# A change to a kernel

A Trainium2 kernel in raw Bass. Each change is traced through the code before it is run; then its result is given, and at the end why.

## The reference

~~~python
import numpy as np
import jax
import jax.numpy as jnp
def _softmax(x, axis=-1):
    return jax.nn.softmax(x, axis=axis)
def _gelu(x):
    return jax.nn.gelu(x, approximate=True)
def _silu(x):
    return jax.nn.silu(x)
def _sigmoid(x):
    return jax.nn.sigmoid(x)
def _layernorm(x, axis=-1, eps=1e-05):
    m = jnp.mean(x, axis=axis, keepdims=True)
    v = jnp.var(x, axis=axis, keepdims=True)
    return (x - m) / jnp.sqrt(v + eps)
def _scatter_add(tgt, idx, src, axis=0):
    return tgt.at[idx].add(src)
def _segment_sum(src, seg, n):
    return jax.ops.segment_sum(src, seg, n)
kernel_name = 'mk_prb_d1_jaxref_r2_d10c29'
def setup_inputs(seed: int=0):
    np.random.seed(seed)
    _w = jnp.asarray
    def _L0_attn_setup():
        import jax, jax.numpy as jnp
        import numpy as np
        B, S, D, H = (4, 1024, 512, 16)
        HD = D // H
        key = jax.random.key(seed)
        ks = jax.random.split(key, 5)
        s = 1.0 / np.sqrt(D)
        return {'x': jax.random.normal(ks[0], (B, S, D), dtype=jnp.float32), 'W_attn': jax.random.normal(ks[1], (D, 3 * D), dtype=jnp.float32) * s, 'b_attn': jnp.zeros((3 * D,), dtype=jnp.float32), 'W_proj': jax.random.normal(ks[2], (D, D), dtype=jnp.float32) * s, 'b_proj': jnp.zeros((D,), dtype=jnp.float32)}
    _L0_attn_in = _L0_attn_setup()
    def _L0_ffn_setup():
        import jax, jax.numpy as jnp
        import numpy as np
        BLOCK = 16
        _GRID = jnp.array([0.0, 0.5, 1.0, 1.5, 2.0, 3.0, 4.0, 6.0], dtype=jnp.float32)
        _MID = jnp.array([0.25, 0.75, 1.25, 1.75, 2.5, 3.5, 5.0], dtype=jnp.float32)
        def fp4_quant_dequant(x):
            shape = x.shape
            xb = x.reshape(shape[:-1] + (shape[-1] // BLOCK, BLOCK))
            scale = jnp.max(jnp.abs(xb), axis=-1, keepdims=True) / 6.0
            scale = jnp.maximum(scale, jnp.float32(1e-12))
            xn = xb / scale
            idx = jnp.searchsorted(_MID, jnp.abs(xn))
            q = _GRID[idx] * jnp.sign(xn) * scale
            return q.reshape(shape)
        def fp4_linear(x, w):
            xq = fp4_quant_dequant(x)
            wq = fp4_quant_dequant(w)
            return jnp.einsum('bsk,nk->bsn', xq, wq)
        key = jax.random.key(seed)
        k1, k2, k3, k4 = jax.random.split(key, 4)
        H, I = (512, 1408)
        x = jax.random.normal(k1, (4, 2048, H), dtype=jnp.float32)
        w_gate = jax.random.normal(k2, (I, H), dtype=jnp.float32) * 0.02
        w_up = jax.random.normal(k3, (I, H), dtype=jnp.float32) * 0.02
        w_down = jax.random.normal(k4, (H, I), dtype=jnp.float32) * 0.02
        return {'x': x, 'w_gate': w_gate, 'w_up': w_up, 'w_down': w_down}
    _L0_ffn_in = _L0_ffn_setup()
    _d = {'L0_attn_x': _L0_attn_in['x'], 'L0_attn_W_attn': _L0_attn_in['W_attn'], 'L0_attn_b_attn': _L0_attn_in['b_attn'], 'L0_attn_W_proj': _L0_attn_in['W_proj'], 'L0_attn_b_proj': _L0_attn_in['b_proj'], 'L0_ffn_w_gate': _L0_ffn_in['w_gate'], 'L0_ffn_w_up': _L0_ffn_in['w_up'], 'L0_ffn_w_down': _L0_ffn_in['w_down']}
    _x0 = _d['L0_attn_x']
    _d['L0_attn_x'] = jax.random.normal(jax.random.fold_in(jax.random.key(seed), 1), (8, 1024, 512), dtype=_x0.dtype)
    del _x0
    return _d
def reference(L0_attn_x, L0_attn_W_attn, L0_attn_b_attn, L0_attn_W_proj, L0_attn_b_proj, L0_ffn_w_gate, L0_ffn_w_up, L0_ffn_w_down):
    def _L0_attn_ref(x, W_attn, b_attn, W_proj, b_proj):
        import jax, jax.numpy as jnp
        import numpy as np
        B, S, D, H = (4, 1024, 512, 16)
        HD = D // H
        Bx, Sx, Dx = x.shape
        qkv = x @ W_attn + b_attn
        q, k, v = jnp.split(qkv, 3, axis=-1)
        q = q.reshape(Bx, Sx, H, HD).transpose(0, 2, 1, 3)
        k = k.reshape(Bx, Sx, H, HD).transpose(0, 2, 1, 3)
        v = v.reshape(Bx, Sx, H, HD).transpose(0, 2, 1, 3)
        att = jnp.einsum('bhqd,bhkd->bhqk', q, k) * HD ** (-0.5)
        causal = jnp.tril(jnp.ones((Sx, Sx), dtype=bool))
        att = jnp.where(causal[None, None], att, -jnp.inf)
        att = jax.nn.softmax(att, axis=-1)
        y = jnp.einsum('bhqk,bhkd->bhqd', att, v)
        y = y.transpose(0, 2, 1, 3).reshape(Bx, Sx, Dx)
        return y @ W_proj + b_proj
    def _L0_ffn_ref(x, w_gate, w_up, w_down):
        import jax, jax.numpy as jnp
        import numpy as np
        BLOCK = 16
        _GRID = jnp.array([0.0, 0.5, 1.0, 1.5, 2.0, 3.0, 4.0, 6.0], dtype=jnp.float32)
        _MID = jnp.array([0.25, 0.75, 1.25, 1.75, 2.5, 3.5, 5.0], dtype=jnp.float32)
        def fp4_quant_dequant(x):
            shape = x.shape
            xb = x.reshape(shape[:-1] + (shape[-1] // BLOCK, BLOCK))
            scale = jnp.max(jnp.abs(xb), axis=-1, keepdims=True) / 6.0
            scale = jnp.maximum(scale, jnp.float32(1e-12))
            xn = xb / scale
            idx = jnp.searchsorted(_MID, jnp.abs(xn))
            q = _GRID[idx] * jnp.sign(xn) * scale
            return q.reshape(shape)
        def fp4_linear(x, w):
            xq = fp4_quant_dequant(x)
            wq = fp4_quant_dequant(w)
            return jnp.einsum('bsk,nk->bsn', xq, wq)
        gate = fp4_linear(x, w_gate)
        y = fp4_linear(x, w_up)
        h = jax.nn.silu(gate) * y
        return fp4_linear(h, w_down)
    x = L0_attn_x
    xn = _layernorm(x, axis=-1)
    x = x + _L0_attn_ref(xn, L0_attn_W_attn, L0_attn_b_attn, L0_attn_W_proj, L0_attn_b_proj) + _L0_ffn_ref(xn, L0_ffn_w_gate, L0_ffn_w_up, L0_ffn_w_down)
    return x
_drawn_inputs = setup_inputs
def setup_inputs(seed=0):
    import zlib
    import numpy as np
    out = dict(_drawn_inputs(seed))
    spreads = {'L0_attn_b_attn': (0.0, 0.1), 'L0_attn_b_proj': (0.0, 0.1)}
    factors = {}
    for name, (base, spread) in spreads.items():
        noise = np.random.default_rng([zlib.crc32(name.encode()), seed]).standard_normal(out[name].shape)
        drawn = base * np.exp(spread * noise) if base else spread * noise
        out[name] = jnp.asarray(drawn.astype(out[name].dtype))
    for name, factor in factors.items():
        out[name] = (out[name] * factor).astype(out[name].dtype)
    return out
~~~

## The kernel

This version passes the check below. Parts that the changes do not touch are left out, as marked.

~~~python
from contextlib import ExitStack
import concourse.bass as bass
from concourse import mybir
P = 128
ALU = mybir.AluOpType
ACT = mybir.ActivationFunctionType
AX = mybir.AxisListType
F32 = mybir.dt.float32
F32R = mybir.dt.float32r
BF16 = mybir.dt.bfloat16
HEADS = 16
EPS = 1e-5
# ... lines 13 to 17 left out
class Memory:
    def __init__(self, nc):
        self.nc, self.top, self.start = nc, -(-nc.sbuf_base // 32) * 32, {}
    def after(self, name, shape, dt=F32):
        self.start[name] = self.top
        size = 4 if dt in (F32, F32R) else 2
        for n in shape[1:]:
            size *= n
        self.top += -(-size // 32) * 32
        return self.nc.alloc_sbuf_tensor_at(name, shape, dt, offset=self.start[name])
    def over(self, name, shape, dt, below, skip=0):
        return self.nc.alloc_sbuf_tensor_at(name, shape, dt, offset=self.start[below] + skip)
# ... lines 30 to 36 stand in the diff
    ST = S // P
    HG = P // HD
    G = HEADS // HG
    PAIRS = HEADS // 2
    HP = 2 * HD
    QC = 512
    NQ = S // QC
    PER = QC // P
    NQK = 2 * G * NQ
# ... lines 46 to 50 left out
    NPARTS = sum(len(parts) for parts in PARTS)
    PART0 = [sum(len(parts) for parts in PARTS[:kt]) for kt in range(ST + 1)]
# ... lines 53 to 55 left out
    for kt in range(RINGED - 1):
        PT0[kt] = 2 * P * sum(ST - k for k in range(kt))
    PT0[RINGED - 1] = PT0[1]
    PT_COLS = 2 * P * sum(ST - k for k in range(RINGED - 1))
    TAIL0 = {kt: 2 * P * sum(ST - k for k in range(RINGED, kt)) for kt in range(RINGED, ST)}
    TAIL = 2 * P * sum(ST - k for k in range(RINGED, ST))
# ... lines 62 to 65 left out
    SUMS = sum(summed(p) for p in range(PAIRS))
    TILES = 2 * ST
    TILE = [(h, q) for h in range(2) for t in range(ST // 2) for q in (ST // 2 + t, ST // 2 - 1 - t)]
    SHARE = [2, 3, 3, 2, 2, 2, 2, 0]
    M_UNIT = 2
    EARLY = TILES - sum(SHARE[:M_UNIT + 1])
    DEN_UNIT = 1
    Y_UNIT = ST - 1
    def beside(p, u):
        first = TILES + EARLY + p * TILES + sum(SHARE[:u])
        return [divmod(n, TILES) for n in range(first, first + SHARE[u]) if n < PAIRS * TILES]
    AHEAD = 2 * NQ
    QK = [(g, r, c) for c in range(NQ) for g in range(AHEAD // 2) for r in range(2)]
# ... lines 79 to 85 stand in the diff
    DN = {use: i for i, use in enumerate(DENSE)}
    ND = len(DENSE)
    assert NQ == 2 and XR == PER and AHEAD == ST - XR and len(QK) == NQK and len(PROJ) == NQK + ST + ST - XR
    assert ND % 2 == 0 and (PAIRS * NPARTS) % ST_RING == 0
    F = w_gate.shape[0]
# ... lines 91 to 97 stand in the diff
        return ctx.enter_context(nc.semaphore(name))
    norm_stats = sb("norm_stats", [P, B * ST, 2])
    wa = sb("wa", [P, 2, KC, 3 * D], F32R)
    stack01 = sb("stack01", [P, 2, 4, S], F32R)
    arena = sb("arena", [P, 2, KC, S], F32R)
    stage = sb("stage", [P, 2, 2, QC])
    v = sb("v", [P, ST, D])
# ... lines 105 to 107 left out
    xs = sb("xs", [P, XR, D])
    yt = sb("yt", [P, G, S])
    wp = sb("wp", [P, KC, D])
    bqk = sb("bqk", [P, 2 * G])
    bvc = sb("bvc", [P, KC])
    bp = sb("bp", [P, D])
# ... lines 114 to 117 left out
    rob = sb("rob", [P, 4, D])
# ... lines 119 to 124 left out
    shared.xsc = sb("xsc", [P, 3, D // BLK])
# ... lines 126 to 163 left out
    den_copy = sem("a_den_copy")
    inv_in = sem("a_inv_in")
    last_inverted = sem("a_last_inverted")
    y_div = sem("a_y_div")
    res_in = [sem(f"a_res_in{i}") for i in range(2)]
# ... lines 169 to 175 stand in the diff
    q_full, q_hi, q_lo = sem("a_q_full"), sem("a_q_hi"), sem("a_q_lo")
    q_out = [sem(f"a_q_out{i}") for i in range(2)]
    wgu_in = sem("a_wgu_in")
    wd_in = sem("a_wd_in")
    ONE = 1
    LOOPED = [*x_in, bn_part, bn_tile, var_eps, rstd, normed, kept, d_full, t_full, t_hi, t_lo, qk_hi, qk_lo, *qk_out,
              v_done, *stack_in, s_full, s_max, m_full, m_hi, m_lo, m_in, st_full, st_exp, pv_done, summed_up, den_full,
              den_copy, den_in, inverted, last_inverted, inv_out, inv_in, y_div, *res_in, o_res, o_sum, *o_out,
# ... lines 184 to 190 stand in the diff
        s = p % SLOTS
        return stack01[:, s] if s < 2 else arena[:, s - 2]
    def bank(kind, i):
        return ps_dense[:, DN[kind, i] % 2]
# ... lines 195 to 197 left out
    def v_head(t, p, h):
        first = (2 * p + h) * HD
        return v[:, t, first:first + HD]
# ... lines 201 to 212 left out
    def y_rows(h, s):
        first = (h + 2 * s) * HD
        return slice(first, first + HD)
# ... lines 216 to 222 left out
        return ps_dense[:, 1] if p % 2 == 0 else ps_y[:, :]
    def den_bank(p):
        return ps_dense[:, 0] if p < PAIRS - 1 else ps_s[:, 0:QC]
    NDEN = PAIRS - 1
# ... lines 227 to 239 stand in the diff
        eng.wait_ge(d_full, ONE + b * ND + DN[kind, i] + 1)
    def x_bank(t):
        return ps_st[:, t % ST_RING]
    HALVES = [(use, half) for use in PROJ for half in (0, 1)][-3 - TILES:-3]
    FIRST = {half: n for n, half in enumerate(HALVES)}
    NEEDS = {("QK", i): (c + 1) * PER for i, (_, _, c) in enumerate(QK)}
    NEEDS.update({("V", t): t + 1 for t in range(ST)})
    def batches(eng, body):
# ... lines 248 to 253 stand in the diff
                sp.wait_ge(w_lo, k - 1)
            sp.dma_start(w_stage(k), w_attn[k * P:(k + 1) * P, :]).then_inc(w_load[k % 2], DMA)
        rows = w_proj.rearrange("(k p) n -> p k n", p=P)
        sp.dma_start(wp[:, :, :], rows).then_inc(b_load, DMA)
        sp.dma_start(bqk[:, :], b_attn[0:2 * D].rearrange("(g p) -> p g", p=P),
                     allow_slow_non_contiguous=True).then_inc(b_load, DMA)
        sp.dma_start(bvc[:, :], b_attn[2 * D:3 * D].rearrange("(g p) -> p g", p=P),
                     allow_slow_non_contiguous=True).then_inc(b_load, DMA)
        sp.dma_start(bp[:, :], b_proj.unsqueeze(0).to_broadcast([P, D])).then_inc(b_load, DMA)
# ... lines 263 to 265 left out
        sp.dma_start(ones_scratch.rearrange("o (t n) -> (o t) n", n=HD), ones[0:2 * S // HD, :]).then_inc(ones_out, DMA)
        sp.wait_ge(ones_out, DMA)
        def load_x(b, t):
            sp.wait_ge(t_hi, ONE + b * ST + max(t - XR + 1, 0))
# ... lines 270 to 286 stand in the diff
            def stack_loads(p):
                g, o = p * 2 // HG, p * 2 % HG * HD
                loads = [(stack(p)[j * HD:(j + 1) * HD, 2 * r:2 * r + 2],
                          qk_scratch[r, part, g, o:o + HP].rearrange("(h d) n -> d h n", h=2))
                         for r, parts in ((0, (0, 1, 0)), (1, (0, 0, 1))) for j, part in enumerate(parts)]
                loads.append((stack(p)[KS:KM, 2:4], ones_scratch.unsqueeze(1).to_broadcast([2, 2, S])))
# ... lines 293 to 300 left out
            loaded = sp.snap(ONE + b * (PAIRS // SLOTS) * LOADS * DMA)
            for s in range(SLOTS):
                sp.wait_ge(stack_in[s], loaded)
            waiting = stack_loads(0) + stack_loads(1)
            for i, (g, r, c) in enumerate(QK):
# ... lines 306 to 312 stand in the diff
                for _ in range(LOADS_AFTER.get(i, 0)):
                    load(*waiting.pop(0))
                if i == 6:
                    store_unit(0)
                    if final:
# ... lines 318 to 324 stand in the diff
            later = stack_loads(2) + stack_loads(3)
            sp.wait_ge(v_done, ONE + b * ST + ST)
            load(*later.pop(LOADS - 1))
            sent = sp.snap(ONE + b * (NQK // 2) * DMA + (NQK // 2) * DMA)
# ... lines 329 to 332 left out
            def den_rows(p):
                sp.wait_ge(den_copy, ONE + b * NDEN + p + 1)
                for r in range(2 * 2):
                    rows = QC // den.shape[1]
                    sp.dma_start(den[r * rows:(r + 1) * rows, :],
                                 dn[r * HD:r * HD + 1].rearrange("o (a k) -> o a k", k=den.shape[1])).then_inc(den_in, DMA)
            def spread(p):
                sp.wait_ge(inverted, ONE + b * NDEN + p + 1)
                sp.dma_start(inv_scratch.rearrange("h (a k) -> (h a) k", k=den.shape[1]), inv[:, :]).then_inc(inv_out, DMA)
                sp.wait_ge(inv_out, ONE + b * NDEN * DMA + (p + 1) * DMA)
                for r in range(2 * 2):
                    sp.dma_start(ob[r * HD:(r + 1) * HD, 0],
                                 inv_scratch[r // 2, r % 2 * QC:(r % 2 + 1) * QC].unsqueeze(0).to_broadcast([HD, QC]))\
                      .then_inc(inv_in, DMA)
            for p in range(PAIRS):
# ... lines 348 to 353 left out
                if p == PAIRS - 3:
                    if final:
                        shared.load_first(sp)
# ... lines 357 to 359 left out
                if p + SLOTS < PAIRS:
                    sp.wait_ge(st_exp, ONE + b * PAIRS * NPARTS + (p + 1) * NPARTS)
                    for args in stack_loads(p + SLOTS):
                        load(*args)
# ... lines 364 to 370 stand in the diff
        pool.memset(causal[:, :], 0.0)
        pool.memset(mx[:, :], 0.0).then_inc(zeroed, 1)
        pool.memset(eps[:, :], EPS)
        pool.memset(mhalf[:, :], -0.5)
# ... lines 375 to 390 left out
        def body(b, final):
            for t in range(XR, ST):
                inv_std(b, t)
            def x_and_bias(t):
                pool.wait_ge(res_in[t % 2], ONE + b * (ST // 2) * DMA + (t // 2 + 1) * DMA)
                nc.gpsimd.tensor_tensor(res[:, t % 2], res[:, t % 2], bp[:, :], ALU.add).then_inc(o_res, 1)
            def sum_up(p, kt):
                pool.wait_ge(st_exp, ONE + b * PAIRS * NPARTS + p * NPARTS + PART0[kt + 1])
                if kt > 1:
                    pool.wait_ge(summed_up, ONE + b * SUMS + p * RINGED + kt)
                both = stage[:, :, :, :].rearrange("p h a n -> p h (a n)")
                cols = slice(kt * P, S)
                if kt == 0:
                    nc.gpsimd.tensor_tensor(both[:, :, 0:P], exps(0)[:, :, 0:P], ones[:, 0:1].unsqueeze(2).to_broadcast([P, 2, P]),
                                            ALU.mult).then_inc(summed_up, 1)
                elif kt == 1:
                    nc.gpsimd.tensor_tensor(both[:, :, cols], exps(0)[:, :, cols], exps(1), ALU.add).then_inc(summed_up, 1)
                else:
                    nc.gpsimd.tensor_tensor(both[:, :, cols], both[:, :, cols], exps(kt), ALU.add).then_inc(summed_up, 1)
            for i in range(2):
                pool.wait_ge(qk_out[i], ONE + b * (NQK // 2) * DMA + (NQK // 2) * DMA)
            for p in range(PAIRS):
                if p == PAIRS - 1 and not final:
                    inv_std(b + 1, 0, XR)
                if p:
                    pool.wait_ge(den_full, ONE + b * PAIRS + p)
                for kt in SUM_ORDER[:summed(p)]:
                    sum_up(p, kt)
            pool.wait_ge(bias_sum, 1)
            for t in range(ST):
                x_and_bias(t)
        batches(pool, body)
    def vector(dve):
        for k in range(KC):
# ... lines 425 to 428 left out
        for k in range(KC):
# ... lines 430 to 442 left out
        def low_of_x(b, t):
            dve.wait_ge(t_hi, ONE + b * ST + t + 1)
            cols = slice(t * P, (t + 1) * P)
            nc.vector.tensor_tensor(arena[:, 1, :, cols], x_bank(t).rearrange("p (k n) -> p k n", k=KC),
# ... lines 447 to 455 left out
        def body(b, final):
# ... lines 457 to 482 left out
            def divide(p):
# ... lines 484 to 488 left out
                first = p % 2 * HP
                for s in range(2):
                    rows = slice(s * HP, (s + 1) * HP)
                    nc.vector.tensor_tensor(by_tile(yt[first:first + HP, p // 2])[:, s::2], by_tile(y_bank(p)[rows]),
# ... lines 493 to 500 left out
                nc.vector.tensor_tensor(ob[:, k % 2], bank("P", k), res[:, k % 2], ALU.add).then_inc(o_sum, 1)
            def low_of_qk(i):
                g, r, c = QK[i]
                dve.wait_ge(qk_hi, ONE + b * NQK + i + 1)
                nc.vector.scalar_tensor_tensor(out=stage[:, i % 2, 1].bitcast(F32R), in0=bank("QK", i),
# ... lines 506 to 508 left out
            def v_of(t):
                filled(dve, b, "V", t)
                nc.vector.tensor_copy(v[:, t], bank("V", t)).then_inc(v_done, 1)
            def link(n, step, ins):
                ins.then_inc(q_chain, 1)
                dve.wait_ge(q_chain, ONE + n * LINKS + step)
            def wide(a):
                return a.unsqueeze(2).to_broadcast([P, NB, BLK])
# ... lines 517 to 523 stand in the diff
                link(n, 2, nc.vector.tensor_scalar(sc[:, 1], sc[:, 0], 1.0 / 6.0, MIN_SCALE, ALU.mult, ALU.max))
                link(n, 3, nc.vector.reciprocal(sc[:, 2], sc[:, 1]))
# ... lines 526 to 532 stand in the diff
                nc.vector.scalar_tensor_tensor(out=d, in0=a, scalar=1.5 * ROUND, in1=d, op0=ALU.max,
                                               op1=ALU.subtract).then_inc(q_d, 1)
# ... lines 535 to 541 stand in the diff
                                        ALU.subtract).then_inc(q_lo, 1)
            def keep():
                dve.wait_ge(rstd, ONE + b * ST + ST)
                nc.vector.tensor_copy(norm_stats[:, bass.ds(b * ST, ST), :], mv[:, :, :]).then_inc(kept, 1)
            aside = {("QK", 0): [(stats, b, 4)], ("QK", 1): [(norm, b, 4), (stats, b, 5)],
                     ("QK", 2): [(norm, b, 5), (stats, b, 6)], ("QK", 3): [(norm, b, 6), (stats, b, 7)],
                     ("V", 0): [(norm, b, 7), (keep,)]}
            for use in PROJ:
                kind, i = use
                if (use, 0) in FIRST:
                    row_max(0, FIRST[use, 0])
                if (use, 1) in FIRST:
                    row_max(0, FIRST[use, 1])
                {"T": lambda t: low_of_x(b, t), "QK": low_of_qk, "V": v_of}[kind](i)
                for step, *args in aside.get(use, []):
                    step(*args)
                if use == ("V", 2):
                    scale_unit(0)
                if use == ("QK", 4):
                    round_unit(0)
                if use == ("QK", 5):
# ... lines 563 to 578 stand in the diff
            for n in range(EARLY):
                row_max(1, n)
            for p in range(PAIRS):
                for u in range(ST):
                    tiles = beside(p, u)
# ... lines 584 to 595 left out
                    if p == PAIRS - 1 and u == M_UNIT:
                        if final:
                            shared.quantise_first(dve)
# ... lines 599 to 609 left out
            else:
                shared.low_of_first(dve)
# ... lines 612 to 626 left out
        batches(dve, body)
    def scalar(act):
        for k in range(KC):
            act.wait_ge(w_load[k % 2], (k // 2 + 1) * DMA)
            nc.scalar.activation(wa[:, 0, k], w_stage(k), ACT.Copy).then_inc(w_hi, 1)
        act.wait_ge(w_lo, KC)
        act.wait_ge(b_load, 4 * DMA)
        def high_of_x(b, t):
            act.wait_ge(t_full, ONE + b * ST + t + 1)
            nc.scalar.activation(arena[:, 0, :, t * P:(t + 1) * P],
# ... lines 637 to 673 stand in the diff
                if kind != "QK":
                    continue
                g, r, _ = QK[i]
                act.wait_ge(qk_out[i % 2], ONE + b * (NQK // 2) * DMA + (i // 2) * DMA)
                filled(act, b, "QK", i)
                nc.scalar.activation(stage[:, i % 2, 0].bitcast(F32R), bank("QK", i), ACT.Identity,
                                     bias=bqk[:, r * G + g:r * G + g + 1]).then_inc(qk_hi, 1)
            def load(k):
                t = OUT[k]
                act.wait_ge(o_sum, ONE + b * ST + max(k - 1, 0))
                act.dma_start(res[:, k % 2], x[b, t * P:(t + 1) * P, :]).then_inc(res_in[k % 2], DMA)
            for i in range(2):
                act.wait_ge(q_out[i], ONE + (slot_turns(b, 2 + i) + (i == 0 and final)) * 2 * DMA)
# ... lines 687 to 698 stand in the diff
                    if kt == RINGED - 1:
                        act.wait_ge(pv_done, ONE + b * PAIRS * ST + p * ST + 2)
                        act.wait_ge(summed_up, ONE + b * SUMS + p * RINGED + FREED[1])
                    elif kt < RINGED and p:
# ... lines 703 to 716 left out
            act.wait_ge(den_full, ONE + b * PAIRS + PAIRS)
            for k in range(2):
                load(k)
            if not final:
# ... lines 721 to 730 stand in the diff
                act.wait_ge(o_sum, ONE + b * ST + k + 1)
                act.dma_start(acc[b, t * P:(t + 1) * P, :], ob[:, k % 2]).then_inc(o_out[k % 2], DMA)
                if k + 2 < ST:
                    load(k + 2)
                if k == 0:
                    magnitudes(one)
                if k == 2:
                    magnitudes(two)
                if k == 3:
                    high_of_unit(one)
                if k == 5:
                    high_of_unit(two)
# ... lines 743 to 749 stand in the diff
        pe.wait_ge(consts, 2)
        for k in range(KC):
            pe.wait_ge(bias_cols, k + 1)
            last = nc.tensor.matmul(ps_y[:, :], yt[:, k, 0:P], wp[:, k, :], start=k == 0, stop=k == KC - 1)
        last.then_inc(bias_full, 1)
        def transpose_x(b, t):
            pe.wait_ge(t_lo, ONE + b * ST + max(t - ST_RING + 1, 0))
            pe.wait_ge(normed, ONE + b * ST + t + 1)
            for k in range(KC):
# ... lines 759 to 763 left out
        def body(b, final):
            def emptied(kind, i):
                n = DN[kind, i] - 2
# ... lines 767 to 770 left out
                s, per = {"QK": (qk_lo, NQK), "V": (v_done, ST), "P": (o_sum, ST)}[k]
                pe.wait_ge(s, ONE + b * per + j + 1)
            def split_product(use, left, right):
                terms = [(k, lh, rh) for k in range(KC) for lh, rh in ((0, 0), (0, 1), (1, 0))]
                for n, (k, lh, rh) in enumerate(terms):
                    if n == len(terms) // 2 and (use, 0) in FIRST:
                        scores(0, FIRST[use, 0])
                        mask_scores(0, FIRST[use, 0])
                    last = nc.tensor.matmul(bank(*use), left(lh, k), right(rh, k), start=n == 0, stop=n == len(terms) - 1)
                last.then_inc(d_full, 1)
                if (use, 1) in FIRST:
                    scores(0, FIRST[use, 1])
                    mask_scores(0, FIRST[use, 1])
            def scores(p, n):
# ... lines 785 to 787 left out
                if n == 0:
                    pe.wait_ge(stack_in[p % SLOTS], ONE + b * (PAIRS // SLOTS) * LOADS * DMA
                               + (p // SLOTS + 1) * LOADS * DMA)
                if (n == 0 and p == 1) or (n == 1 and p > 1):
                    pe.wait_ge(m_lo, ONE + b * PAIRS + p)
                if p > 1 and n == EARLY + sum(SHARE[:DEN_UNIT]) + 1:
# ... lines 794 to 802 left out
                h, q = TILE[n]
                nc.tensor.matmul(scores_bank(p, n)[:, q * P:(q + 1) * P], identb[:, :], causal[:, :], start=False,
                                 stop=True).then_inc(s_full, 1)
            def maxima(p):
# ... lines 807 to 813 stand in the diff
                    last = nc.tensor.transpose(ps_y[:, k * P:(k + 1) * P], unit_space[i % 2][:, 1, k * P:(k + 1) * P],
                                               ident[:, :])
                last.then_inc(q_full, 1)
            def transposed_scores(p, kt, i):
# ... lines 818 to 840 left out
            def denominators(p):
                pe.wait_ge(summed_up, ONE + b * SUMS + p * RINGED + summed(p))
                if p + 2 < PAIRS:
                    pe.wait_ge(s_max, ONE + b * PAIRS * TILES + (p + 2) * TILES + EARLY + sum(SHARE[:DEN_UNIT]))
# ... lines 845 to 857 left out
            for use in PROJ:
                kind, i = use
                if kind == "T":
                    transpose_x(b, i)
                    continue
                emptied(*use)
                if NEEDS[use] > split:
                    split = NEEDS[use]
                    pe.wait_ge(t_lo, ONE + b * ST + split)
                if kind == "QK":
                    g, r, c = QK[i]
                    split_product(use, lambda l, k: wa[:, l, k, r * D + g * P:r * D + (g + 1) * P],
                                  lambda l, k: arena[:, l, k, c * QC:(c + 1) * QC])
                else:
                    split_product(use, lambda l, k: arena[:, l, k, i * P:(i + 1) * P],
# ... lines 873 to 881 stand in the diff
            pe.wait_ge(v_done, ONE + b * ST + ST)
            for n in range(EARLY):
                scores(1, n)
                mask_scores(1, n)
# ... lines 886 to 926 left out
            else:
                shared.transpose_first(pe)
# ... lines 929 to 931 left out
                    last = nc.tensor.matmul(bank("P", k), yt[:, g, t * P:(t + 1) * P], wp[:, g, :],
                                            start=g == 0, stop=g == G - 1)
# ... lines 934 to 954 left out
        batches(pe, body)
    def all_quantised(eng):
        for i in range(2):
            eng.wait_ge(q_out[i], ONE + (UNITS + 1 - i) // 2 * 2 * DMA)
    def all_added(eng):
        for i in range(2):
            eng.wait_ge(o_out[i], ONE + B * (ST // 2) * DMA)
    def projected(eng):
        eng.wait_ge(o_sum, ONE + B * ST)
    def x_read(eng):
        eng.wait_ge(t_lo, ONE + B * ST)
    shared.norm_stats, shared.ident = norm_stats, ident
    shared.wgu_in, shared.wd_in = wgu_in, wd_in
    shared.all_quantised, shared.all_added, shared.projected, shared.x_read = all_quantised, all_added, projected, x_read
    return sync, gpsimd, vector, scalar, tensor
def feed_forward(nc, ctx, memory, shared, x, F, acc, wq, out):
    N, D = x.shape
    KC, FC = D // P, F // P
    NT = N // P
    CH = [(f, min(512, F - f)) for f in range(0, F, 512)]
    TR = [(f, min(8, FC - f)) for f in range(0, FC, 8)]
    assert len(CH) == 3 and len(TR) == 2
    X_AT = FC * 3 * 2 // 3
    DMA = 16
    def sem(name):
        return ctx.enter_context(nc.semaphore(name))
    over = memory.over
    wgu = over("wgu", [P, 2, 2 * FC, D], F32R, "wa")
    wd = over("wd", [P, 2, FC, D], F32R, "arena", 2 * 2 * FC * D * 4 - 2 * KC * 3 * D * 4 - 2 * 4 * 2 * D * 4)
    xqt = over("xqt", [P, 2, KC, P], F32R, "v", 3 * D * 2 * 4)
    xt = over("xt", [P, D], F32, "xs")
    xq = over("xq", [P, D], F32, "xs", D * 4)
    xa = over("xa", [P, D], F32, "xs", 2 * D * 4)
    xd = over("xd", [P, D], F32, "xs", 3 * D * 4)
# ... lines 989 to 993 left out
    hqt = over("hqt", [P, 2, FC, P], F32R, "yt")
    at = over("at", [P, D], F32, "yt", 2 * FC * P * 4)
    ot = over("ot", [P, D], F32, "yt", 2 * FC * P * 4 + D * 4)
    silu = over("silu", [P, 3, 512], F32, "wp")
    ident, norm_stats, xsc = shared.ident, shared.norm_stats, shared.xsc
    shared.wd = wd
    ps = ctx.enter_context(nc.psum_tensor("f_ps", [P, 3, 2, 512], F32))
    ps_o = ctx.enter_context(nc.psum_tensor("f_ps_o", [P, D], F32))
# ... lines 1002 to 1015 left out
    def wide(a):
        return a.unsqueeze(2).to_broadcast([P, a.shape[1], BLK])
    LINKS = 5
    def quantise(chain, base, src, t, d, a, sc, scaled, absed, abs_value, done, free=lambda: None,
# ... lines 1020 to 1031 left out
        aside()
        nc.vector.wait_ge(absed, abs_value)
        link(nc.vector.scalar_tensor_tensor(out=d, in0=a, scalar=1.5 * ROUND, in1=t, op0=ALU.max, op1=ALU.add))
        nc.vector.scalar_tensor_tensor(out=d, in0=a, scalar=1.5 * ROUND, in1=d, op0=ALU.max,
                                       op1=ALU.subtract).then_inc(done[0], 1)
# ... lines 1037 to 1050 stand in the diff
            sp.dma_start(xt[:, :], x[bass.ds(t * P, P), :]).then_inc(x_in, DMA)
        def load_acc(t):
            sp.dma_start(at[:, :], acc[bass.ds(t * P, P), :]).then_inc(a_in, DMA)
        def store(t):
            sp.wait_ge(o_add, t + 1)
# ... lines 1056 to 1062 stand in the diff
        load_acc(0)
        for t in range(2, 4):
            sp.wait_ge(x_t, t)
            load_x(t)
        with sp.Fori(4, NT) as t:
# ... lines 1068 to 1076 left out
    def load_first(sp):
        shared.x_read(sp)
        sp.dma_start(xt[:, :], x[0:P, :]).then_inc(x_in, DMA)
    shared.load_first = load_first
    def quantise_x(dve, t):
# ... lines 1082 to 1084 left out
        nc.vector.tensor_scalar(xd[:, :], xt[:, :], norm_stats[:, bass.ds(t, 1), 0], norm_stats[:, bass.ds(t, 1), 1],
# ... lines 1086 to 1089 left out
    def low_of_x(dve, t):
        dve.wait_ge(xt_hi, t + 1)
        nc.vector.tensor_tensor(xqt[:, 1], ps[:, 2, 0].rearrange("p (k n) -> p k n", k=KC),
                                xqt[:, 0].bitcast(F32), ALU.subtract).then_inc(xt_lo, 1)
    def vector(dve):
# ... lines 1095 to 1115 left out
        def step(t, first=False, second=False, last=False):
            if not first:
# ... lines 1118 to 1120 left out
            if not first and not second:
                add(t - 2)
            if not first:
# ... lines 1124 to 1130 left out
        shared.all_quantised(dve)
        step(0, first=True)
        step(1, second=True)
        with dve.Fori(2, NT - 1) as t:
# ... lines 1135 to 1141 left out
    shared.quantise_first = lambda dve: quantise_x(dve, 0)
    shared.low_of_first = lambda dve: low_of_x(dve, 0)
# ... lines 1144 to 1146 left out
    def high_of_x(act, t):
        act.wait_ge(xt_full, t + 1)
        nc.scalar.activation(xqt[:, 0], ps[:, 2, 0].rearrange("p (k n) -> p k n", k=KC), ACT.Copy).then_inc(xt_hi, 1)
    shared.abs_first = lambda act: abs_x(act, 0)
    shared.high_of_first = lambda act: high_of_x(act, 0)
    def scalar(act):
# ... lines 1153 to 1164 left out
        def step(t, first=False, last=False):
            if not first:
# ... lines 1167 to 1169 left out
            if not first:
# ... lines 1171 to 1177 left out
        step(0, first=True)
        with act.Fori(1, NT - 1) as t:
# ... lines 1180 to 1184 left out
    def transpose_x(pe, t):
        pe.wait_ge(x_q, t + 1)
        for k in range(KC):
            last = nc.tensor.transpose(ps[:, 2, 0, k * P:(k + 1) * P], xq[:, k * P:(k + 1) * P], ident[:, :])
        last.then_inc(xt_full, 1)
    shared.transpose_first = lambda pe: transpose_x(pe, 0)
    def tensor(pe):
# ... lines 1192 to 1197 left out
        def gate_up(t, c):
            f, n = CH[c]
            for gu in range(2):
                terms = [(k, a, b) for k in range(KC) for a, b in ((0, 0), (0, 1), (1, 0))]
                for i, (k, a, b) in enumerate(terms):
                    last = nc.tensor.matmul(ps[:, [0, 1, 1][c], gu, 0:n].rearrange("p (j n) -> p j n", n=P), xqt[:, a, k],
                                            wgu[:, b, gu * FC + f // P:gu * FC + (f + n) // P, k * P:(k + 1) * P],
                                            start=i == 0, stop=i == len(terms) - 1)
            last.then_inc(gu_full, 1)
        def down(t, next_x=False):
            terms = [(k, a, b) for k in range(FC) for a, b in ((0, 0), (0, 1), (1, 0))]
            for i, (k, a, b) in enumerate(terms):
                if next_x and i == X_AT:
                    transpose_x(pe, t + 2)
                last = nc.tensor.matmul(ps_o[:, :], hqt[:, a, k], wd[:, b, k], start=i == 0, stop=i == len(terms) - 1)
            last.then_inc(o_full, 1)
        def step(t, first=False, second=False, last=False):
            pe.wait_ge(xt_lo, t + 1)
# ... lines 1216 to 1222 stand in the diff
            gate_up(t, 1)
            if not first:
                pe.wait_ge(h_q, t)
                transpose_h(t - 1, 0)
# ... lines 1227 to 1230 left out
            if first:
                transpose_x(pe, t + 1)
            else:
                pe.wait_ge(ht_lo, t * 2)
                if second:
                    pe.wait_ge(shared.wd_in, DOWN_LOADS * DMA)
                    shared.projected(pe)
# ... lines 1238 to 1240 left out
        step(0, first=True)
        step(1, second=True)
        with pe.Fori(2, NT - 1) as t:
# ... lines 1244 to 1253 left out
def layer(nc, x, w_attn, b_attn, w_proj, b_proj, w_gate, w_up, w_down, out):
    B, S, D = x.shape
    groups = D // P
    with ExitStack() as ctx:
        qk_scratch = nc.dram_tensor("qk_scratch", (2, 2, groups, P, S), F32).ap()
# ... lines 1259 to 1271 stand in the diff
        def _(sp):
            attend[0](sp)
            feed[0](sp)
        @block.gpsimd
        def _(pool):
            attend[1](pool)
        @block.vector
        def _(dve):
# ... lines 1280 to 1282 left out
        def _(act):
# ... lines 1284 to 1286 left out
        def _(pe):
# ... lines 1288 to 1291 left out
def kernel(**inputs):
# ... lines 1293 to 1298 left out
    for name in _INS:
        a = _np.ascontiguousarray(inputs[name])
        arrays[f"in_{name}"] = a
        args.append(nc.dram_tensor(f"in_{name}", a.shape, _mybir.dt.from_np(a.dtype), kind="ExternalInput").ap())
    shape = tuple(inputs["L0_attn_x"].shape)
    args.append(nc.dram_tensor("out_0", shape, _mybir.dt.float32, kind="ExternalOutput").ap())
# ... lines 1305 to 1307 left out
~~~

## The check

Each version is built for the chip and then run in the instruction-level simulator with its race detector on. The run must end, and the outputs must be finite and agree with the reference within bounds. A version can fail by a data race, a semaphore race, a deadlock, NaN or inf, wrong values, a read of memory that it has not written, or a refusal by the build. The simulator fills memory that was never written with NaN and refuses most reads of bytes that still belong to an earlier tile.

## Change 1, to the kernel above

~~~diff
--- before.py
+++ after.py
@@ -30,7 +30,7 @@
 class Shared:
     pass
 def attention(nc, ctx, banks, memory, shared, x, w_attn, b_attn, w_proj, b_proj, w_gate, w_up, w_down, qk_scratch, ones_scratch,
-              inv_scratch, acc, raw, wq):
+              inv_scratch, acc, wq):
     B, S, D = x.shape
     HD = D // HEADS
     KC = D // P
@@ -79,7 +79,7 @@
     QK += [(g, r, c) for g in range(AHEAD // 2, G) for r in range(2) for c in range(NQ)]
     GROUP0 = max(i for i, (g, _, _) in enumerate(QK) if g == 0) + 1
     OUT = [*range(ST // 2, ST), *range(ST // 2)]
-    PROJ = """QK0 QK1 QK2 T4 QK3 T5 V0 T6 V1 T7 V2 QK4 QK5 V3 QK6 V4 QK7 V5
+    PROJ = """QK0 QK1 QK2 T4 QK3 T5 V0 T6 V1 T7 V2 QK4 QK5 V3 V4 V5 QK6 QK7
               QK8 QK9 QK10 QK11 QK12 QK13 QK14 QK15 V6 V7""".split()
     PROJ = [(use.rstrip("0123456789"), int(use.lstrip("TQKV"))) for use in PROJ]
     DENSE = [use for use in PROJ if use[0] != "T"] + [("P", k) for k in range(ST)]
@@ -91,7 +91,10 @@
     FC = F // P
     UNITS = 3 * FC
     PER_BATCH = 4
-    assert UNITS == B * PER_BATCH + 1 and D == KC * P and PER_BATCH == 4
+    GATE, UP, DOWN = range(3)
+    LEFT = [(UP, FC - 1), *((DOWN, u) for u in range(B - 1, FC))]
+    REST = [(0, FC - B + 1, GATE, B - 1), (FC - B + 1, B - 1, UP, B - 1)]
+    assert UNITS == B * PER_BATCH + 1 and D == KC * P and PER_BATCH == 4 and len(LEFT) == PER_BATCH + 1
     NB = D // BLK
     sb = memory.after
     def sem(name):
@@ -169,7 +172,6 @@
     o_res = sem("a_o_res")
     o_sum = sem("a_o_sum")
     o_out = [sem(f"a_o_out{i}") for i in range(2)]
-    q_raw = sem("a_q_raw")
     q_in = [sem(f"a_q_in{i}") for i in range(2)]
     q_chain = sem("a_q_chain")
     q_t, q_abs, q_d, q_q = sem("a_q_t"), sem("a_q_abs"), sem("a_q_d"), sem("a_q_q")
@@ -184,7 +186,7 @@
               *q_in, q_chain, q_t, q_abs, q_d, q_q, q_full, q_hi, q_lo, *q_out]
     DMA = 16
     LOADS = 7
-    LOADS_AFTER = {6: 5, 7: 2, **{i: 1 for i in range(9, NQK)}}
+    LOADS_AFTER = {GROUP0 - 1: LOADS, **{i: 1 for i in range(9, NQK)}}
     def w_stage(k):
         return pt[:, (k % 2) * 3 * D:(k % 2 + 1) * 3 * D]
     def stack(p):
@@ -227,13 +229,20 @@
     unit_space = [pt[:, i * 5 * D:(i + 1) * 5 * D].rearrange("p (a n) -> p a n", a=5) for i in range(2)]
     unit_scales = [pt[:, 10 * D + i * 3 * NB:10 * D + (i + 1) * 3 * NB].rearrange("p (a n) -> p a n", a=3) for i in range(2)]
     LINKS = 5
-    def unit_of(b, final, i):
-        if not final:
-            return b * PER_BATCH + i, b * PER_BATCH + i
-        return b * PER_BATCH + i, [b * PER_BATCH, b * PER_BATCH + 1, UNITS - 1, b * PER_BATCH + 2, b * PER_BATCH + 3][i]
+    def turn(b, i):
+        return b * PER_BATCH + i
+    def unit_of(b, rest, i):
+        if rest is None:
+            return LEFT[i]
+        matrix, first = rest
+        return [(GATE, b), (DOWN, b), (UP, b), (matrix, b + first)][i]
+    def weights(matrix, u):
+        if matrix == DOWN:
+            return w_down.rearrange("(r p) f -> p r f", p=P)[:, :, bass.ds(u * P, P)]
+        return [w_gate, w_up][matrix][bass.ds(u * P, P), :]
     def slot_turns(b, i):
         return b * (PER_BATCH // 2) + i // 2
-    DOWN_READY = [(0, 0, UNITS - 3 - 2 * FC), (1, FC - 1, 1)]
+    DOWN_READY = FC - 2
     def beside_projection(final):
         return (3, 4) if final else (2, 3)
     def filled(eng, b, kind, i):
@@ -248,6 +257,11 @@
         with eng.Fori(0, B - 1) as b:
             body(b, False)
         body(B - 1, True)
+    def batches_and_rest(eng, body):
+        for first, end, matrix, unit in REST:
+            with eng.Fori(first, end) as b:
+                body(b, False, (matrix, unit - first))
+        body(B - 1, True, None)
     def sync(sp):
         for k in range(KC):
             if k >= 2:
@@ -270,17 +284,20 @@
             sp.dma_start(xs[:, t % XR], x[b, t * P:(t + 1) * P, :]).then_inc(x_in[t % XR], DMA)
         for t in range(XR):
             load_x(0, t)
-        def body(b, final):
+        def body(b, final, rest):
             for t in range(XR, ST):
                 load_x(b, t)
             def load_unit(i):
-                sp.dma_start(unit_space[i % 2][:, 0], raw[unit_of(b, final, i)[1]]).then_inc(q_in[i % 2], DMA)
+                matrix, u = unit_of(b, rest, i)
+                space = unit_space[i % 2][:, 0]
+                if matrix == DOWN:
+                    space = space.rearrange("p (r n) -> p r n", n=P)
+                sp.dma_start(space, weights(matrix, u)).then_inc(q_in[i % 2], DMA)
             def store_unit(i):
-                n, unit = unit_of(b, final, i)
-                sp.wait_ge(q_lo, ONE + n + 1)
+                matrix, u = unit_of(b, rest, i)
+                sp.wait_ge(q_lo, ONE + turn(b, i) + 1)
                 for half in range(2):
-                    sp.dma_start(wq[half, :, unit], unit_space[i % 2][:, 3 + half]).then_inc(q_out[i % 2], DMA)
-            sp.wait_ge(q_raw, 6 * DMA)
+                    sp.dma_start(wq[half, :, matrix * FC + u], unit_space[i % 2][:, 3 + half]).then_inc(q_out[i % 2], DMA)
             sp.wait_ge(q_lo, ONE + b * PER_BATCH)
             for i in range(2):
                 load_unit(i)
@@ -306,7 +323,7 @@
                 sp.wait_ge(qk_lo, ONE + b * NQK + i + 1)
                 sp.dma_start(qk_scratch[r, :, g, :, c * QC:(c + 1) * QC].rearrange("l p n -> p l n"),
                              stage[:, i % 2].bitcast(F32)).then_inc(qk_out[i % 2], DMA)
-                if i == GROUP0:
+                if i == GROUP0 - 1:
                     sent = sp.snap(ONE + b * (NQK // 2) * DMA + GROUP0 // 2 * DMA)
                     for h in range(2):
                         sp.wait_ge(qk_out[h], sent)
@@ -318,7 +335,7 @@
                         load_unit(2)
                 if i == 7:
                     store_unit(1)
-                if i == 9 and final:
+                if i == 11 and final:
                     store_unit(2)
             assert not waiting
             maxima(0)
@@ -364,7 +381,7 @@
             sp.wait_ge(den_full, ONE + b * PAIRS + PAIRS)
             for i in beside_projection(final):
                 load_unit(i)
-        batches(sp, body)
+        batches_and_rest(sp, body)
     def gpsimd(pool):
         pool.memset(ident[:, :], 0.0)
         pool.memset(identb[:, :], 0.0)
@@ -517,7 +534,7 @@
             def in_blocks(a):
                 return a.rearrange("p (n k) -> p n k", k=BLK)
             def scale_unit(i):
-                n, _ = unit_of(b, final, i)
+                n = turn(b, i)
                 w, t, sc = unit_space[i % 2][:, 0], unit_space[i % 2][:, 1], unit_scales[i % 2]
                 dve.wait_ge(q_in[i % 2], ONE + (slot_turns(b, i) + 1) * DMA)
                 link(n, 1, nc.vector.tensor_reduce(sc[:, 0], in_blocks(w), axis=AX.X, op=ALU.max, apply_absolute_value=True))
@@ -526,7 +543,7 @@
                 link(n, 4, nc.vector.tensor_scalar(sc[:, 2], sc[:, 2], TIE, None, ALU.mult))
                 nc.vector.tensor_tensor(in_blocks(t), in_blocks(w), wide(sc[:, 2]), ALU.mult).then_inc(q_t, 1)
             def round_unit(i):
-                n, _ = unit_of(b, final, i)
+                n = turn(b, i)
                 d, t, a, sc = *(unit_space[i % 2][:, k] for k in range(3)), unit_scales[i % 2]
                 dve.wait_ge(q_abs, ONE + n + 1)
                 link(n, 5, nc.vector.scalar_tensor_tensor(out=d, in0=a, scalar=1.5 * ROUND, in1=t, op0=ALU.max, op1=ALU.add))
@@ -535,7 +552,7 @@
                 dve.wait_ge(q_d, ONE + n + 1)
                 nc.vector.tensor_tensor(in_blocks(t), in_blocks(d), wide(sc[:, 1]), ALU.mult).then_inc(q_q, 1)
             def low_of_unit(i):
-                n, _ = unit_of(b, final, i)
+                n = turn(b, i)
                 dve.wait_ge(q_out[i % 2], ONE + slot_turns(b, i) * 2 * DMA)
                 dve.wait_ge(q_hi, ONE + n + 1)
                 nc.vector.tensor_tensor(unit_space[i % 2][:, 4].bitcast(F32R), ps_y[:, :], unit_space[i % 2][:, 3],
@@ -563,16 +580,16 @@
                     scale_unit(1)
                 if use == ("V", 3):
                     round_unit(1)
-                if use == ("QK", 6):
+                if use == ("V", 4):
                     low_of_unit(0)
-                if use == ("QK", 7):
+                if use == ("V", 5):
                     low_of_unit(1)
                 if final:
-                    if use == ("V", 4):
+                    if use == ("QK", 7):
                         scale_unit(2)
-                    if use == ("V", 5):
+                    if use == ("QK", 8):
                         round_unit(2)
-                    if use == ("QK", 9):
+                    if use == ("QK", 10):
                         low_of_unit(2)
                 if use == PROJ[-2]:
                     split_max(0)
@@ -637,37 +654,31 @@
                                  x_bank(t).rearrange("p (k n) -> p k n", k=KC), ACT.Copy).then_inc(t_hi, 1)
         for t in range(XR):
             high_of_x(0, t)
-        act.dma_start(raw[0:FC].rearrange("u p n -> (u p) n"), w_gate).then_inc(q_raw, DMA)
-        act.dma_start(raw[FC:2 * FC].rearrange("u p n -> (u p) n"), w_up).then_inc(q_raw, DMA)
-        for r in range(KC):
-            act.dma_start(raw[2 * FC:UNITS, :, r * P:(r + 1) * P],
-                          w_down[r * P:(r + 1) * P].rearrange("p (u n) -> u p n", n=P)).then_inc(q_raw, DMA)
-        def body(b, final):
+        def body(b, final, rest):
             def magnitudes(i):
-                n, _ = unit_of(b, final, i)
+                n = turn(b, i)
                 act.wait_ge(q_t, ONE + n + 1)
                 nc.scalar.activation(unit_space[i % 2][:, 2], unit_space[i % 2][:, 1], ACT.Abs, scale=ROUND).then_inc(q_abs, 1)
             def high_of_unit(i):
-                n, _ = unit_of(b, final, i)
+                n = turn(b, i)
                 act.wait_ge(q_out[i % 2], ONE + slot_turns(b, i) * 2 * DMA)
                 act.wait_ge(q_full, ONE + n + 1)
                 nc.scalar.activation(unit_space[i % 2][:, 3].bitcast(F32R), ps_y[:, :], ACT.Copy).then_inc(q_hi, 1)
             def store_unit(i):
-                n, unit = unit_of(b, final, i)
-                act.wait_ge(q_lo, ONE + n + 1)
+                matrix, u = unit_of(b, rest, i)
+                act.wait_ge(q_lo, ONE + turn(b, i) + 1)
                 for half in range(2):
-                    act.dma_start(wq[half, :, unit], unit_space[i % 2][:, 3 + half]).then_inc(q_out[i % 2], DMA)
+                    act.dma_start(wq[half, :, matrix * FC + u], unit_space[i % 2][:, 3 + half]).then_inc(q_out[i % 2], DMA)
             for kind, i in PROJ:
                 if (kind, i) == ("QK", 4):
                     magnitudes(0)
                 if (kind, i) == ("QK", 6):
                     magnitudes(1)
                     high_of_unit(0)
-                if (kind, i) == ("QK", 7):
                     high_of_unit(1)
-                    if final:
-                        magnitudes(2)
-                if (kind, i) == ("QK", 9) and final:
+                if (kind, i) == ("QK", 8) and final:
+                    magnitudes(2)
+                if (kind, i) == ("QK", 10) and final:
                     high_of_unit(2)
                 if kind == "T":
                     high_of_x(b, i)
@@ -687,12 +698,9 @@
             if final:
                 act.wait_ge(v_done, ONE + b * ST + ST)
                 act.wait_ge(qk_lo, ONE + b * NQK + NQK)
-                shared.load_gate_up(act, 0)
             for p in range(PAIRS):
-                if final and p == PAIRS - 2:
-                    shared.load_gate_up(act, 1)
-                if final and p == PAIRS - 1:
-                    shared.load_gate_up(act, 2)
+                if final:
+                    shared.load_gate_up(act, p)
                 for kt in range(ST):
                     if final and p == PAIRS - 1 and kt == RINGED:
                         shared.abs_first(act)
@@ -721,10 +729,9 @@
                 for t in range(XR):
                     high_of_x(b + 1, t)
             else:
-                for n, first, units in DOWN_READY:
-                    for half in range(2):
-                        act.dma_start(shared.wd[:, half, first:first + units].bitcast(F32),
-                                      wq[half, :, 2 * FC + first:2 * FC + first + units]).then_inc(wd_in, DMA)
+                for half in range(2):
+                    act.dma_start(shared.wd[:, half, 0:DOWN_READY].bitcast(F32),
+                                  wq[half, :, 2 * FC:2 * FC + DOWN_READY]).then_inc(wd_in, DMA)
                 shared.high_of_first(act)
             one, two = beside_projection(final)
             for k, t in enumerate(OUT):
@@ -743,7 +750,7 @@
                 if k == 6:
                     store_unit(one)
             store_unit(two)
-        batches(act, body)
+        batches_and_rest(act, body)
     def tensor(pe):
         pe.wait_ge(w_lo, KC)
         pe.wait_ge(b_load, 4 * DMA)
@@ -807,7 +814,7 @@
                 pe.wait_ge(s_max, ONE + b * PAIRS * TILES + (p + 1) * TILES)
                 nc.tensor.transpose(maxima_bank(p), mx[:, :], ident[:, :]).then_inc(m_full, 1)
             def transpose_unit(i):
-                n, _ = unit_of(b, final, i)
+                n = turn(b, i)
                 pe.wait_ge(q_lo, ONE + n)
                 pe.wait_ge(q_q, ONE + n + 1)
                 for k in range(KC):
@@ -873,9 +880,9 @@
                                   lambda l, k: wa[:, l, k, 2 * D:3 * D])
                 if use == ("V", 3):
                     transpose_unit(0)
-                if use == ("V", 4):
+                if use == ("V", 5):
                     transpose_unit(1)
-                if use == ("QK", 8) and final:
+                if use == ("QK", 9) and final:
                     transpose_unit(2)
                 if use == PROJ[-2]:
                     maxima(0)
@@ -1037,14 +1044,13 @@
         nc.vector.wait_ge(done[0], done[1])
         nc.vector.tensor_tensor(blocks(t), blocks(d), wide(sc[:, 1]), ALU.mult).then_inc(done[2], 1)
     x_d, h_d = sem("f_x_d"), sem("f_h_d")
-    PIECES = [[(0, 0, 2 * FC), (1, 0, 2)], [(1, 2, 16)], [(1, 18, 4)]]
-    GATE_UP_LOADS = sum(len(piece) for piece in PIECES)
-    DOWN_LOADS = 6
+    PIECES = [(0, 0, 5), (0, 5, 5), (0, 10, 5), (0, 15, 7), (1, 0, 2), (1, 2, 8), (1, 10, 8), (1, 18, 4)]
+    DOWN_LOADS = 4
     assert 2 * FC == 22 and FC == 11
-    def load_gate_up(act, n):
-        for half, first, units in PIECES[n]:
-            act.dma_start(wgu[:, half, first:first + units].bitcast(F32),
-                          wq[half, :, first:first + units]).then_inc(shared.wgu_in, DMA)
+    def load_gate_up(act, p):
+        half, first, units = PIECES[p]
+        act.dma_start(wgu[:, half, first:first + units].bitcast(F32),
+                      wq[half, :, first:first + units]).then_inc(shared.wgu_in, DMA)
     shared.load_gate_up = load_gate_up
     def sync(sp):
         def load_x(t):
@@ -1056,7 +1062,7 @@
             sp.dma_start(out[bass.ds(t * P, P), :], ot[:, :]).then_inc(o_out, DMA)
         shared.all_quantised(sp)
         for half in range(2):
-            sp.dma_start(wd[:, half, FC - 3:FC - 1].bitcast(F32), wq[half, :, 3 * FC - 3:3 * FC - 1]).then_inc(shared.wd_in, DMA)
+            sp.dma_start(wd[:, half, FC - 2:FC].bitcast(F32), wq[half, :, 3 * FC - 2:3 * FC]).then_inc(shared.wd_in, DMA)
         sp.wait_ge(x_t, 1)
         load_x(1)
         shared.all_added(sp)
@@ -1216,7 +1222,7 @@
             if not first:
                 pe.wait_ge(ht_lo, t * 2 - 2)
             if first:
-                pe.wait_ge(shared.wgu_in, GATE_UP_LOADS * DMA)
+                pe.wait_ge(shared.wgu_in, len(PIECES) * DMA)
             gate_up(t, 0)
             if not first:
                 pe.wait_ge(h_mul, t * 3)
@@ -1259,13 +1265,12 @@
         ones_scratch = nc.dram_tensor("ones_scratch", (2, S), F32).ap()
         inv_scratch = nc.dram_tensor("inv_scratch", (2, S), F32).ap()
         acc = nc.dram_tensor("acc_scratch", (B, S, D), F32).ap()
-        raw = nc.dram_tensor("raw_scratch", (3 * (w_gate.shape[0] // P), P, D), F32).ap()
         wq = nc.dram_tensor("wq_scratch", (2, P, 3 * (w_gate.shape[0] // P), D), F32).ap()
         flat = "b s d -> (b s) d"
         memory, shared = Memory(nc), Shared()
         with ExitStack() as banks:
             attend = attention(nc, ctx, banks, memory, shared, x, w_attn, b_attn, w_proj, b_proj, w_gate, w_up, w_down,
-                               qk_scratch, ones_scratch, inv_scratch, acc, raw, wq)
+                               qk_scratch, ones_scratch, inv_scratch, acc, wq)
         feed = feed_forward(nc, ctx, memory, shared, x.rearrange(flat), w_gate.shape[0], acc.rearrange(flat), wq, out.rearrange(flat))
         block = ctx.enter_context(nc.Block())
         @block.sync
~~~

### Trace

**Step 1. The hunks in order.**
- `attention` and `layer`: the `raw` argument and `raw_scratch` go.
- `PROJ`: V4 and V5 move ahead of QK6 and QK7.
- Constants: `LEFT` and `REST` are new, `q_raw` is removed, `LOADS_AFTER` moves seven loads to `GROUP0 - 1`.
- `turn`, `unit_of`, `weights`, `DOWN_READY`: a new map from turns to weight units.
- `batches_and_rest`: two loops plus the final body, for sync and scalar.
- sync: unit loads come straight from the weights; the `q_raw` wait goes; the scratch wait moves to i = 5 and the final `store_unit(2)` to i = 11.
- vector, scalar, tensor: unit steps sit at other uses; the raw copies go.
- scalar: one gate/up piece per pair; one range of `wd`.
- feed_forward: eight `PIECES`, four `DOWN_LOADS`, sync loads the last two down units, and `wgu_in` is awaited at 8 × 16.

**Step 2. Is each unit quantised once?** B = 8, FC = 11, so `LEFT` = UP 10 and DOWN 7..10, five entries. `REST` = (0, 4, GATE, 7), (4, 7, UP, 7). Trip b = 0 gives GATE 0, DOWN 0, UP 0, GATE 7; b = 3 ends with GATE 10. The second loop passes first = 7 − 4 = 3: b = 4 gives UP 7 and b = 6 gives UP 9. GATE 0..10, UP 0..10 and DOWN 0..10 each occur once, 33 in all. Both bodies on `batches_and_rest` take `rest`; the other engines use only `turn(b, i)`, so counters still run 4b + i.

**Step 3. Are the direct loads the same bytes?** The old raw unit held `w_down[r*P + p, u*128 + n]` at column r·128 + n. The new source `"(r p) f -> p r f"` sliced by `bass.ds(u * P, P)` is [128, 4, 128], and the space is viewed as `p (r n) -> p r n`. The layout agrees, with contiguous 512-byte runs. One DMA adds 16 to `q_in`, which `scale_unit` counts.

**Step 4. What did the `q_raw` wait also order?** `unit_space` lies on `pt`, as does `w_stage`, columns 0 to 6D. The raw copies were issued after `act.wait_ge(w_lo, KC)`, so the removed wait kept `load_unit(0)` behind the readers of `w_stage`. Sync's own `w_lo` waits reach only KC − 2. The body first runs `load_x(0, 4..7)`, which waits `t_hi >= ONE + max(t - XR + 1, 0)`, values 2 to 5. Past the starting `ONE`, `t_hi` is raised only by `high_of_x`, issued by scalar after `w_lo >= KC`. That chain reaches sync before the first unit load and replaces the lost order.

**Step 5. Do the first stack loads see finished scratch?** QK 0..3 are c = 0 of groups 0 and 1, QK4 and QK5 are group 0 with c = 1, so `GROUP0` = 6. At i = 5 each `qk_out` parity has three stores, and `sent` asks exactly 3 × 16; the Trainium skill's DMA page says only the full increment means all data has landed, and here no later store has been issued to fill the count. Seven loads serve pair 0 in group 0. Uses 9..15 pop seven more for pair 1, also group 0; 14 in all satisfies `assert not waiting`.

**Step 6. Can the new projection order deadlock?** Dense positions are V2 6, QK4 7, QK5 8, V3 9, V4 10, V5 11, QK6 12.
- Vector: scale 0 after V2, round 0 after QK4, scale 1 after QK5, round 1 after V3, low 0 after V4, low 1 after V5.
- Scalar: magnitudes 0 before QK4; magnitudes 1, high 0, high 1 before QK6.
- Tensor: transpose 0 after V3, transpose 1 after V5.

Round 1 needs magnitudes 1, which needs only scale 1 and scalar past QK5. Transpose 0 needs round 0. V5 needs position 9 emptied, and vector copies V3 before round 1. Transpose 1 needs low 0, which needs high 0, which needs transpose 0. High 1 follows transpose 1, low 1 follows high 1, and QK6 needs only V4 copied. Scalar blocking before QK6 holds nothing that these require.

**Step 7. The final batch's third unit.** Sync issues `load_unit(2)` at i = 6 after `q_lo` shows low 0. Scale 2 follows QK7; magnitudes 2 precede QK8 on scalar; round 2 follows QK8; transpose 2 follows QK9; high 2 precedes QK10; low 2 follows QK10. Each needs only an earlier use. Sync's store at i = 11 comes after vector has passed QK11's low part. `high_of_unit(2)` waits for unit 0's stores before overwriting its space.

`HALVES` takes halves 37 to 52, from QK8's second half; positions 18 onward of `PROJ` are unchanged. Scores of pair 0 therefore start where they did, and low 2 on `ps_y` is ahead of the maxima after `PROJ[-2]`, since those wait for all row maxima.

**Step 8. Gate/up pieces against live memory.** `wgu` starts on `wa` (49152 bytes); a unit is 2048 bytes and a half 45056. Half 0 and units 0..1 of half 1 end at 49152, inside `wa`, free after the `v_done` and `qk_lo` waits. Units 2..9 are stack slot 0, 10..17 slot 1, 18..21 the first half of slot 2. They load at p = 5, 6, 7, when pairs 4, 5, 6, the last users, have been exponentiated on scalar. Do the loads precede a pending matmul read? The exponentials consume the transposed scores; their exact waits are in lines left out. Slot 1 at p = 6 and slot 2 at p = 7 keep their former places, and slot 0 at p = 5 stands in the same relation to pair 4.

**Step 9. Are the quantised rows written before they load?** Scalar waits `q_out[0]` for 15 + 1 = 16 turns and `q_out[1]` for 15. Slot 0 has 14 turns before the last batch plus turns 0 and 2; slot 1 has 14 plus turn 1. UP 10, DOWN 7 and DOWN 8 are thus in `wq`, and every gate/up row with them. `wd` 0..8 reads rows 22..30, all stored. Sync loads DOWN 9 and 10, turns 3 and 4, after `all_quantised`, which asks 17 and 16 turns.

**Step 10. New `wd` bytes.** `wd` starts at arena + 8192. Unit 8 of half 1 is arena + 47104, which is `v` tile 3; unit 8 of half 0 is inside stack slot 3. The earlier code wrote unit 10 at that point, `v` tile 5 and also slot 3. The load follows `den_full` for all eight pairs, and tile 3 is read at an earlier kt than tile 5. Counts: two DMAs on scalar and two on sync make `DOWN_LOADS` = 4; eight pieces make the `wgu_in` wait 128. Both are met.

**Step 11. Forecast.** No fault emerged. The riskiest access is the first `load_unit` into `pt` without `q_raw`; the `t_hi` wait in `load_x` closes it. Second is slot 0's overwrite at p = 5, which rests partly on exponential waits not printed. Register use of the extra loop body on sync and scalar cannot be judged from the page. A pass is the likelier outcome.

Verdict before the run: it passes the check (chance of passing: 86 in 100).

### Result

The version passed the check. It also gave the right result on a Trainium2 chip.

## Why change 1 passed

A near version produced NaN or inf:

~~~text
NonfiniteError: wq_scratch has 196608 nan elements, 42.857142857142854%
~~~

From that version to this one:

~~~diff
--- before.py
+++ after.py
@@ -94,5 +94,5 @@
     GATE, UP, DOWN = range(3)
     LEFT = [(UP, FC - 1), *((DOWN, u) for u in range(B - 1, FC))]
-    REST = [(0, FC - B + 1, GATE, B - 1), (FC - B + 1, B - 1, UP, 2 * (B - 1) - FC)]
+    REST = [(0, FC - B + 1, GATE, B - 1), (FC - B + 1, B - 1, UP, B - 1)]
     assert UNITS == B * PER_BATCH + 1 and D == KC * P and PER_BATCH == 4 and len(LEFT) == PER_BATCH + 1
     NB = D // BLK
~~~

The likeliest place to break is the map from turns to weight units. Before, turn n took raw unit n, except that the last batch took unit 32 before 30 and 31; now `unit_of` derives matrix and index from `b` and `rest`, and `store_unit`, on sync and on scalar, picks the row `matrix * FC + u` of `wq` from it. With B = 8 and FC = 11, the plain entries give GATE, DOWN and UP 0 to 6, and `LEFT` gives UP 10 and DOWN 7 to 10. `REST` must then give GATE 7 to 10 at b = 0 to 3 and UP 7 to 9 at b = 4 to 6. Since `batches_and_rest` passes `unit - first`, the second entry needs `B - 1` = 7: 7 − 4 = 3, so b + 3 is 7, 8, 9.

The near version's `2 * (B - 1) - FC` is 3, hence −1 after the subtraction. UP 3, 4, 5 were quantised twice, and UP 7, 8, 9, rows 18, 19, 20 of `wq`, were never written. The message fits: 196608 is 3 × 128 × 512, and 42.857% is 3 of 7 units. Likely that is the piece `(0, 15, 7)`, rows 15 to 21. The rule comes from the code and the check: every row loaded must have been stored, because unwritten memory is NaN.

The trace in hindsight. The forecast was right. Step 2 decided it: it ran both loops and found UP 7 at b = 4 and UP 9 at b = 6, the first and the last of the three units that the near version lost. Step 4 rightly replaced the order lost with `q_raw` by the `t_hi` wait, since scalar issues `high_of_x` only after `act.wait_ge(w_lo, KC)`. Step 8's exponential waits and step 10's "tile 3 is read at an earlier kt than tile 5" rested on left-out lines. The pass settles, for the simulator, the doubts about those overwrites and about registers for the extra loop body; the chip's right result agrees with it.

To carry over. When a change replaces a running unit number by a map over loop ranges, list every unit that each trip produces, including any offset subtracted at the call, and check that each row later loaded is stored exactly once.
